# A change to a kernel

A Trainium2 kernel in raw Bass. Each change is traced through the code before it is run; then its result is given, and at the end why.

## The inputs

From the reference program:

~~~python
kernel_name = 'mk_perceiver_d1_seqx_r2_18a80c'
~~~

The reference program's inputs, by name, type and shape:

~~~text
x: float32 [4, 128, 512]
ctx_768: float32 [4, 2048, 384]
L0_xattn_Wq: float32 [512, 512]
L0_xattn_bq: float32 [512]
L0_xattn_Wk: float32 [384, 512]
L0_xattn_bk: float32 [512]
L0_xattn_Wv: float32 [384, 512]
L0_xattn_bv: float32 [512]
L0_attn_W_dq: float32 [512, 128]
L0_attn_W_uq: float32 [128, 512]
L0_attn_q_ln_g: float32 [128]
L0_attn_q_ln_b: float32 [128]
L0_attn_W_dkv: float32 [512, 128]
L0_attn_W_ukv: float32 [128, 1024]
L0_attn_kv_ln_g: float32 [128]
L0_attn_kv_ln_b: float32 [128]
L0_attn_W_o: float32 [512, 512]
L0_ffn_gate_w: float32 [16, 512]
L0_ffn_bias_e: float32 [16]
L0_ffn_up_w: float32 [16, 256, 512]
L0_ffn_down_w: float32 [16, 512, 256]
L0_ffn_shared_up: float32 [1024, 512]
L0_ffn_shared_down: float32 [512, 1024]
~~~

## The kernel

This version passes the check below. Parts that the changes do not touch are left out, as marked.

~~~python
from contextlib import ExitStack
import math
import numpy as np
import concourse.bass as bass
from concourse import mybir
P = 128
F32 = mybir.dt.float32
F32R = mybir.dt.float32r
U8 = mybir.dt.uint8
I32 = mybir.dt.int32
ALU = mybir.AluOpType
ACT = mybir.ActivationFunctionType
AX = mybir.AxisListType
SHARED_BLOCKS = 4
def layer_program(nc, x, ctx_in, ctxT_in, wqT, wkT, wv, wd, wu, woT, experts, bq, bk, bv, gate, bias_e,
                  gammas_betas, out):
    NB, S, D = x.shape
# ... lines 18 to 26 left out
    ROWS = P // DH
    HT = HEADS // ROWS
    NX = experts.shape[0]
    NE = gate.shape[2]
    NSH = NX - NE
    IC = 2
    HALF = DC * IC * P
    T = NB * S
# ... lines 35 to 52 left out
    with ExitStack() as es:
        def sb(name, shape, dt=F32):
            return es.enter_context(nc.sbuf_tensor(name, shape, dt))
        def at(name, shape, offset, dt=F32):
            return nc.alloc_sbuf_tensor_at(name, shape, dt, offset=offset)
        def f32(ap):
            return ap.bitcast(F32)
# ... lines 60 to 89 left out
        raw = sb("raw", [P, 2, 2 * HALF])
        qk_s_at = -(-nc.sbuf_base // 32) * 32
        qk_s = sb("qk_s", [P, 2, D])
        v_s = sb("v_s", [P, 2, D])
        hw_at = -(-nc.sbuf_base // 32) * 32
# ... lines 95 to 136 left out
        def wx_place(e):
            return wx_at + e * EXPERT_B
# ... lines 139 to 143 left out
        qk_h = at("qk_h", [P, TC, T], qk_at, F32R)
        qk_l = at("qk_l", [P, TC, T], qk_at + TC * T * 4, F32R)
# ... lines 146 to 148 left out
        UW = at("UW", [P, 4 * HALF], uw_at, F32R)
        DW = at("DW", [P, 4 * HALF], dw_at, F32R)
        wq_h, wq_l = UW[:, 0:2 * HALF], UW[:, 2 * HALF:4 * HALF]
# ... lines 152 to 162 left out
        def hwT(u):
            even = hwT_first if u < NB * ROWS // 2 else hwT_last
# ... lines 165 to 184 stand in the diff
        xsT = at("xsT", [P, 2, D], raw_at + NXS * D * 4)
        hs = at("hs", [P, 2, IC * P], raw_at + (NXS + 2) * D * 4)
        hsT = at("hsT", [P, 2, IC * P], raw_at + (NXS + 3) * D * 4)
        ys = at("ys", [P, NYS, D], qk_s_at)
        NC = 4
        up_copy = [at(f"up_copy{i}", [P, HALF], xT_at + i * HALF * 4) for i in range(NC)]
        down_copy = [at(f"down_copy{i}", [P, HALF], (ring_at, hw_at)[i // 2] + i % 2 * HALF * 4) for i in range(NC)]
        d3_w = at("d3_w", [P, IC, D], wx_place(0))
        yr = [[at(f"yr{b}_{i}", [P, 2, D], wx_place(1 + 2 * b + i)) for i in range(2)] for b in range(NB)]
        act3 = at("act3", [P, IC, T], wt_at)
        NL = NYS
        zeros = at("zeros", [P, D], xn_at)
        token_no = at("token_no", [P, T], ring_at + 2 * HALF * 4)
        of_token = at("of_token", [P, NL, T], raw_at, F32R)
        ys_h = at("ys_h", [P, NYS, D], qk_s_at, F32R)
        ys_l = [at(f"ys_l{i}", [P, D], (qk_s_at + NYS * D * 4, xn_at, xn_at + D * 4)[i], F32R) for i in range(NL)]
# ... lines 201 to 210 left out
        after = [qk_at + QK_B]
        def small(name, shape, dt=F32):
            o = after[0]
            after[0] += -(-math.prod(shape[1:]) // 8) * 32
            assert after[0] <= wx_place(8)
# ... lines 216 to 242 left out
        bank = [es.enter_context(nc.psum_tensor(f"bank{i}", [P, 512], F32)) for i in range(8)]
        x_in, small_in = [sem(f"x_in{b}") for b in range(NB)], sem("small_in")
        raw_in = [sem("raw_in0"), sem("raw_in1")]
# ... lines 246 to 254 left out
        u_hi, u_lo, d_hi, d_lo = sem("u_hi"), sem("u_lo"), sem("d_hi"), sem("d_lo")
# ... lines 256 to 259 left out
        cThi_ok, cTlo_ok, s_mm, s_ok, xnb_ok, w_ok, wT_mm, wT_ok, o_mm, o_ok = (sem(n) for n in (
            "cThi_ok", "cTlo_ok", "s_mm", "s_ok", "xnb_ok", "w_ok", "wT_mm", "wT_ok", "o_mm", "o_ok"))
        oT_mm, oThi_ok, oTlo_ok, att_mm, down_mm, var2_ok, rstd2_ok, cqn_ok, cqT_mm, cf_ok = (sem(n) for n in (
            "oT_mm", "oThi_ok", "oTlo_ok", "att_mm", "down_mm", "var2_ok", "rstd2_ok", "cqn_ok", "cqT_mm", "cf_ok"))
        qkv_mm, qkv_ok, hs_mm, hnb_ok, exp_ok, hrd_ok, hw_ok, hwT_mm, hwT_ok, a_mm, ahi_ok, alo_ok, wo_mm, x2_ok = (sem(n) for n in (
            "qkv_mm", "qkv_ok", "hs_mm", "hnb_ok", "exp_ok", "hrd_ok", "hw_ok", "hwT_mm", "hwT_ok", "a_mm", "ahi_ok", "alo_ok", "wo_mm", "x2_ok"))
        lg_mm, rexp_ok, sel_ok, cnt_mm, cnt_ok, ent_ok, ent_mm, idx_ok = (sem(n) for n in (
            "lg_mm", "rexp_ok", "sel_ok", "cnt_mm", "cnt_ok", "ent_ok", "ent_mm", "idx_ok"))
        up_mm, relu_ok, sq_ok, g_ok, acc_mm, base_ok, y_out = (sem(n) for n in (
            "up_mm", "relu_ok", "sq_ok", "g_ok", "acc_mm", "base_ok", "y_out"))
# ... lines 270 to 282 left out
        IN_SLOT = (2, 1)
        NSMALL = 5
        def tok(b):
            return slice(b * S, (b + 1) * S)
        LAG = 5
        POST = NCH - 1 + LAG + 1
        U_STEP = POST + 4
        UNITS = NB * ROWS
        WO_STEP = U_STEP + ROWS - 1 + 3
        STEPS = WO_STEP + NCH * (NB - 1) + 3
        B_S, B_W, B_O, B_POST, B_A = 2, 3, 4, 5, 7
        B_ACC, B_UP = (1, B_O, B_A, B_S), ((B_POST, 0), (6, B_W))
        def rows_bank(b):
# ... lines 296 to 307 stand in the diff
            return (B_S, 1)[g % 2]
        def hs_bank(u):
            return 0 if u % 2 else 6
        def batch_at(step, first):
            b, r = divmod(step - first, NCH)
            return b if r == 0 and 0 <= b < NB else None
        def unit_at(step, lag):
            u = step - U_STEP - lag
            return u if 0 <= u < UNITS else None
        order = sorted([(POST + 1 + NCH * b, "middle", b) for b in range(NB)] +
                       [(WO_STEP + 1 + NCH * b, "last", b) for b in range(NB)])
        norm_no = {(kind, b): NB + i for i, (_, kind, b) in enumerate(order)}
        def copy_no(g, q):
            return (NQ - 1) * (g - GS) + q - 1
        def place(g, q):
# ... lines 323 to 328 left out
        def _(sp):
# ... lines 330 to 346 left out
            def load_item(n, src, cols):
                sp.dma_start(raw[:, n % 2, 0:cols], src.rearrange("p c n -> p (c n)")).then_inc(raw_in[n % 2], 16)
# ... lines 349 to 371 left out
            def load_expert(e):
                n = 2 * HALF if e < NSH - 1 else HALF
                sp.dma_start(raw[:, e % 2, 0:n], experts[e, :, 0:n]).then_inc(raw_in[e % 2], 16)
            sp.wait_ge(w_lo, LO_O)
            load_expert(0)
            load_expert(1)
            def load_routed(e):
# ... lines 379 to 385 stand in the diff
                sp.wait_ge(d_lo, e + 1)
                load_expert(e + FIRST)
# ... lines 388 to 406 stand in the diff
            sp.wait_ge(zeros_out, 16 * NL)
            for i in range(NYS):
# ... lines 409 to 418 left out
        def _(pool):
# ... lines 420 to 441 left out
            for h in range(DC):
                inverse_root(h)
                pool.wait_ge(wk_hi, h + 1)
                nc.gpsimd.tensor_tensor(wk2[:, 1, h, 0:TD], raw[:, 1, h * TD:(h + 1) * TD], f32(wk2[:, 0, h, 0:TD]),
                                        ALU.subtract).then_inc(wk_lo_ok, 1)
            for step in range(1, STEPS):
# ... lines 448 to 458 left out
                if (b := batch_at(step, WO_STEP)) is not None:
# ... lines 460 to 462 left out
                    nc.gpsimd.dma_start(x_rows[tok(b), :], xn[:, n % 2, :]).then_inc(rows_out[b], 16)
# ... lines 464 to 469 left out
            pool.wait_ge(u_hi, NSH)
            nc.gpsimd.tensor_tensor(u_part(NSH - 1, 1), raw[:, 1, 0:HALF], f32(u_part(NSH - 1, 0)), ALU.subtract).then_inc(u_lo_pool, 1)
# ... lines 472 to 505 left out
        def _(act_e):
            copy = nc.scalar.copy
            def item_hi(n, dst, cols):
                act_e.wait_ge(raw_in[n % 2], 16 * (n // 2))
                copy(dst, raw[:, n % 2, 0:cols]).then_inc(w_hi, 1)
            def up_hi(e):
# ... lines 512 to 517 stand in the diff
                copy(xT_h[:, :, tok(b)], src[:, :].rearrange("p (c t) -> p c t", c=DC)).then_inc(xhi_ok, 1)
            def chunk_hi(g, t):
                if t == 0:
                    act_e.wait_ge(ctxT_at[g % RING_T], 16 * (g // RING_T + 1))
                if g >= 2 and t == 0:
                    act_e.wait_ge(s_mm, g - 1)
# ... lines 524 to 546 stand in the diff
                copy(wq_h[:, h * D:(h + 1) * D], raw[:, 0, h * D:(h + 1) * D]).then_inc(wq_hi, 1)
                copy(wk2[:, 0, h, 0:TD], raw[:, 1, h * TD:(h + 1) * TD]).then_inc(wk_hi, 1)
# ... lines 549 to 570 left out
            for step in range(1, STEPS):
                if (b := batch_at(step, WO_STEP)) is not None:
# ... lines 573 to 582 stand in the diff
                    if step < U_STEP:
                        chunk_hi(step, 2)
# ... lines 585 to 590 left out
                if (b := batch_at(step, POST)) is not None:
                    act_e.wait_ge(oT_mm, b + 1)
                    copy(oT_h, bank[B_POST][:, 0:TD]).then_inc(oThi_ok, 1)
                if U_STEP <= step < G:
# ... lines 595 to 607 left out
                if (b := batch_at(step, POST + 3)) is not None:
                    for i in (1, 0):
                        act_e.wait_ge(qkv_mm, 3 * b + 2 - i)
                        nc.scalar.activation(qk_s[:, i, :], bank[(B_S, B_POST)[i]][:], ACT.Identity,
                                             scale=(HSCALE, 1.0)[i]).then_inc(qkv_ok, 1)
                if (b := batch_at(step, WO_STEP + 1)) is not None:
                    rows_hi(norm_no["last", b], b, bank[rows_bank(b)])
# ... lines 615 to 622 stand in the diff
                    if step == DOWN_SPLIT[e]:
                        down_hi(e)
# ... lines 625 to 635 left out
                if (b := batch_at(step, POST + 1)) is not None:
                    rows_hi(norm_no["middle", b], b, bank[B_POST])
                if (b := batch_at(step, POST + 2)) is not None:
                    act_e.wait_ge(cqT_mm, b + 1)
                    act_e.wait_ge(qkv_mm, 3 * b)
                    for i in range(2):
                        last = nc.scalar.activation(cf[:, i, :], bank[B_POST][:, i * P:(i + 1) * P], ACT.Identity,
# ... lines 643 to 647 left out
                if (b := batch_at(step, NCH)) is not None:
                    chunk_weights(b, 0)
# ... lines 650 to 659 stand in the diff
                    act_e.wait_ge(hsT_mm, g - 1)
                nc.scalar.activation(hs[:, g % 2, :], bank[B_H[g % 2]][:, 0:IC * P], ACT.Relu).then_inc(hs_ok, 1)
            def group_hidden_T(g):
# ... lines 663 to 665 left out
                nc.scalar.activation(hsT[:, g % 2, :], bank[B_HT[g % 2]][:, 0:IC * P], ACT.Square).then_inc(hsT_ok, 1)
# ... lines 667 to 676 left out
            def copy_up(g, expert):
                q = NQ - 1
                if g == GS:
                    act_e.wait_ge(up_mm, IC * NSH)
# ... lines 681 to 684 left out
                copy(up_copy[place(g, q)][:], WX[:, bass.ds(expert * (2 * HALF), HALF)]).then_inc(up_third, 1)
            def copy_down(g, expert):
                q = NQ - 1
                if g == GS:
                    act_e.wait_ge(acc_mm, NSH - 1)
                if (v := last_user(g, q)) is not None:
                    act_e.wait_ge(ys_mm, v + 1)
                copy(down_copy[place(g, q)][:], WX[:, bass.ds(expert * (2 * HALF) + HALF, HALF)]).then_inc(down_third, 1)
# ... lines 693 to 707 left out
        def _(dve):
# ... lines 709 to 714 left out
            def item_lo(n, hi, lo, cols):
                dve.wait_ge(w_hi, n - W_V + 1)
                V_.tensor_tensor(lo, raw[:, n % 2, 0:cols], f32(hi), ALU.subtract).then_inc(w_lo, 1)
            def up_lo(e):
                dve.wait_ge(u_hi, e + 1)
                V_.tensor_tensor(u_part(e, 1), raw[:, e % 2, 0:HALF], f32(u_part(e, 0)), ALU.subtract).then_inc(u_lo, 1)
            def down_lo(e):
                dve.wait_ge(d_hi, e + 1)
                V_.tensor_tensor(d_part(e, 1), raw[:, e % 2, HALF:2 * HALF], f32(d_part(e, 0)), ALU.subtract).then_inc(d_lo, 1)
# ... lines 724 to 727 left out
            def normalise(n, b):
                if n >= 2:
                    dve.wait_ge(xT_mm, n - 1)
                    kind, before = order[n - 2 - NB][1:] if n - 2 >= NB else ("first", 0)
# ... lines 732 to 734 left out
                V_.tensor_scalar(xn[:, n % 2, :], res[:, b, :], mv[:, n, 0:1], rstd[:, n:n + 1],
                                 ALU.subtract, ALU.mult).then_inc(xn_ok, 1)
            def rows_lo(n, b, src):
                dve.wait_ge(xhi_ok, n + 1)
                V_.tensor_tensor(xT_l[:, :, tok(b)], src[:, :].rearrange("p (c t) -> p c t", c=DC),
                                 f32(xT_h[:, :, tok(b)]), ALU.subtract).then_inc(xlo_ok, 1)
            def mask_and_max(u, between=lambda: None):
# ... lines 742 to 747 left out
                between()
                V_.tensor_reduce(out=hnb[:, b, r * HT:(r + 1) * HT], in_=s3, op=ALU.max, axis=AX.X,
                                 negate=True).then_inc(hnb_ok, 1)
            def inverse_sums(u):
# ... lines 752 to 764 stand in the diff
                h = n // 2
                while h:
                    pairs = c[:].rearrange("p (m x) -> p m x", x=2 * h * (n + 1))
                    first, second = (pairs[:, :, o:o + h * n].rearrange("p m (i j) -> p m i j", j=n)[:, :, :, 0:h] for o in (h, h * n))
                    v_first, v_second = (flat(v).rearrange("p (m k h) -> p m k h", k=2, h=h)[:, :, k, :] for k in range(2))
                    shape = [P, NB * n // (2 * h), h, h]
                    V_.tensor_tensor(first, v_second.unsqueeze(2).to_broadcast(shape), v_first.unsqueeze(3).to_broadcast(shape), ALU.is_gt)
                    last = V_.tensor_tensor(second, v_first.unsqueeze(2).to_broadcast(shape), v_second.unsqueeze(3).to_broadcast(shape), ALU.is_ge)
# ... lines 773 to 776 left out
            def routing():
# ... lines 778 to 780 left out
                dve.wait_ge(rexp_ok, NB)
# ... lines 782 to 810 left out
            def rows_of_groups():
                counts = bank[B_A][:, NB * NE:NB * NE + NE]
# ... lines 813 to 846 left out
            def group_entries():
# ... lines 848 to 854 left out
                V_.scalar_tensor_tensor(out=to_row[:], in0=s_ent[:], scalar=1.0, in1=s_free[:],
                                        op0=ALU.subtract, op1=ALU.add).then_inc(idx_ok, 1)
# ... lines 857 to 859 left out
            def query_lo(h):
                dve.wait_ge(wq_hi, h + 1)
                V_.tensor_tensor(wq_l[:, h * D:(h + 1) * D], raw[:, 0, h * D:(h + 1) * D], f32(wq_h[:, h * D:(h + 1) * D]),
                                 ALU.subtract).then_inc(wq_lo_ok, 1)
# ... lines 864 to 872 left out
            V_.tensor_tensor(wk2[:, 1, :, TD:TDB], keys, f32(wk2[:, 0, :, TD:TDB]), ALU.subtract).then_inc(bk_ok, 1)
# ... lines 874 to 886 left out
            for d in range(DC):
                dve.wait_ge(mhi_ok, d + 1)
                V_.tensor_tensor(M2[:, 1, d, :], bank[d][:, 0:TDB], f32(M2[:, 0, d, :]), ALU.subtract).then_inc(mlo_ok, 1)
            def chunk_lo(g, t):
                dve.wait_ge(cThi_ok, TC * g + t + 1)
                V_.tensor_tensor(cT[:, g % 2, 1, t, :], ring_T[:, g % RING_T, t, :], f32(cT[:, g % 2, 0, t, :]),
                                 ALU.subtract).then_inc(cTlo_ok, 1)
# ... lines 894 to 898 left out
            for t in range(TC):
                dve.wait_ge(qkhi_ok, t + 1)
                V_.scalar_tensor_tensor(out=qk_l[:, t, :], in0=bank[4 + t][:], scalar=bias4[:, t:t + 1],
                                        in1=f32(qk_h[:, t, :]), op0=ALU.add, op1=ALU.subtract).then_inc(qklo_ok, 1)
            def small_parts():
                dve.wait_ge(small_in, 16 * NSMALL)
                link(V_.tensor_copy(gate_h[:], gate_s[:]))
                V_.tensor_tensor(gate_l[:], gate_s[:], f32(gate_h[:]), ALU.subtract).then_inc(small_ok, 1)
# ... lines 907 to 911 left out
                dve.wait_ge(c_ok, 1)
            for step in range(1, STEPS):
# ... lines 914 to 922 stand in the diff
                    if step < U_STEP:
                        chunk_lo(step, 2)
                if (b := batch_at(step, POST + 1)) is not None:
                    dve.wait_ge(att_mm, b + 1)
                    dve.wait_ge(bv_ok, 1)
                    link(V_.tensor_tensor(res[:, b, :], bank[B_POST][:], res[:, b, :], ALU.add))
# ... lines 929 to 931 left out
                if (b := batch_at(step, POST)) is not None:
                    dve.wait_ge(oThi_ok, b + 1)
                    V_.tensor_tensor(oT_l, bank[B_POST][:, 0:TD], f32(oT_h), ALU.subtract).then_inc(oTlo_ok, 1)
# ... lines 935 to 943 left out
                if (u := unit_at(step, 1)) is not None and step > G + 1 and u < UNITS - 1:
# ... lines 945 to 970 left out
                if (b := batch_at(step, POST + 2)) is not None:
                    dve.wait_ge(down_mm, b + 1)
                    for i in range(2):
                        last = V_.bn_stats(stats2[:, b, i, :], bank[B_POST][:, i * P:(i + 1) * P])
# ... lines 975 to 980 left out
                    for i in range(2):
                        last = V_.tensor_scalar(cqn[:, i * P:(i + 1) * P], bank[B_POST][:, i * P:(i + 1) * P],
                                                mv2[:, b, i, 0:1], rstd2[:, b, i:i + 1], ALU.subtract, ALU.mult)
                    last.then_inc(cqn_ok, 1)
                if (b := batch_at(step, POST + 1)) is not None:
                    rows_lo(norm_no["middle", b], b, bank[B_POST])
                if (b := batch_at(step, POST - 1)) is not None:
# ... lines 988 to 993 left out
                    V_.tensor_scalar(onorm[:], bank[B_O][:, 0:TD], xrd[:, b:b + 1], None, ALU.mult).then_inc(o_ok, 1)
                if (b := batch_at(step, WO_STEP)) is not None:
                    dve.wait_ge(wo_mm, b + 1)
# ... lines 997 to 999 left out
                if step == G + 1:
# ... lines 1001 to 1008 stand in the diff
                    if step == DOWN_SPLIT[e]:
                        down_lo(e)
            routing()
            gated_half(0, 1)
# ... lines 1013 to 1019 stand in the diff
                dve.wait_ge(xsT_mm, g + 1)
# ... lines 1021 to 1028 left out
            def copy_up(g, q, expert):
                if g == GS and q == 1:
                    dve.wait_ge(up_mm, IC * NSH)
# ... lines 1032 to 1035 left out
                V_.tensor_copy(up_copy[place(g, q)][:], WX[:, bass.ds(expert * (2 * HALF), HALF)]).then_inc(up_copied, 1)
            def copy_down(g, q, expert):
                if g == GS and q == 1:
                    dve.wait_ge(acc_mm, NSH - 1)
                if (v := last_user(g, q)) is not None:
                    dve.wait_ge(ys_mm, v + 1)
                V_.tensor_copy(down_copy[place(g, q)][:], WX[:, bass.ds(expert * (2 * HALF) + HALF, HALF)]).then_inc(down_copied, 1)
            group_rows(0)
            group_rows(1)
            dve.wait_ge(acc_mm, NSH - 1)
            for b in range(NB):
                V_.tensor_tensor(res[:, b, :], bank[B_ACC[b]][:], res[:, b, :], ALU.add).then_inc(base_ok, 1)
# ... lines 1048 to 1051 left out
            def results_lo(g):
                i = g - (NG - NL)
                dve.wait_ge(ys_ok, g + 1)
                V_.scalar_tensor_tensor(out=ys_l[i][:], in0=bank[B_Y[g % 2]][:], scalar=s_cw[:, g:g + 1],
                                        in1=f32(ys_h[:, g % NYS, :]), op0=ALU.mult, op1=ALU.subtract).then_inc(ylo_ok, 1)
# ... lines 1057 to 1086 left out
        def _(pe):
            mm = nc.tensor.matmul
            def split_mm(dst, a, b, start, stop):
                mm(dst, a[0], b[1], start=start, stop=False)
                mm(dst, a[0], b[0], start=False, stop=False)
                return mm(dst, a[1], b[0], start=False, stop=stop)
# ... lines 1093 to 1098 left out
            def queries_to_keys(h):
# ... lines 1100 to 1103 left out
                for d in range(DC):
                    o = h * D + d * P
                    last = split_mm(bank[d][:, 0:TDB], (wq_h[:, o:o + P], wq_l[:, o:o + P]), (wk2[:, 0, h, :], wk2[:, 1, h, :]),
# ... lines 1107 to 1119 left out
            for c in range(DC):
                pe.wait_ge(mlo_ok, c + 1)
                for t in range(TC):
                    last = split_mm(bank[4 + t][:], (M2[:, 0, c, t * P:(t + 1) * P], M2[:, 1, c, t * P:(t + 1) * P]),
# ... lines 1124 to 1133 left out
            def query_constants():
                for b in range(NB):
                    for c in range(DC):
# ... lines 1137 to 1143 stand in the diff
                for m in range(IC):
                    for c in range(DC):
# ... lines 1146 to 1194 stand in the diff
                if u >= 2:
                    pe.wait_ge(exp_ok, u)
# ... lines 1197 to 1202 left out
            def unit_T(u, step):
# ... lines 1204 to 1206 left out
                elif u >= 1:
                    pe.wait_ge(hwT_ok, u)
                for j in range(HT):
# ... lines 1210 to 1215 stand in the diff
                if 0 <= g < G:
                    b, c = divmod(g, NCH)
# ... lines 1218 to 1220 left out
                    elif g >= 1:
# ... lines 1222 to 1226 left out
                if (b := batch_at(step, POST)) is not None:
                    pe.wait_ge(o_ok, b + 1)
                    if b >= 1:
                        pe.wait_ge(qkv_ok, 3 * b - 1)
                    for t in range(TC):
                        last = nc.tensor.transpose(bank[B_POST][:, t * P:(t + 1) * P], onorm[:, t * P:(t + 1) * P], ident[:])
                    last.then_inc(oT_mm, 1)
                g = step - 1
                if 0 <= g < G:
# ... lines 1236 to 1239 left out
                    elif g >= 2:
# ... lines 1241 to 1243 left out
                    for t in range(TC):
                        last = split_mm(bank[s_bank(g)][:], (qk_h[:, t, tok(b)], qk_l[:, t, tok(b)]),
# ... lines 1246 to 1259 left out
                if (b := batch_at(step, POST + 3)) is not None:
                    pe.wait_ge(cf_ok, b + 1)
                    pe.wait_ge(wu_in, 16)
                    for i in (1, 0):
# ... lines 1264 to 1267 left out
                        for j in range(HT):
                            last = mm(bank[(B_S, B_POST)[i]][:, j * P:(j + 1) * P], wu_s[:, i * D + j * P:i * D + (j + 1) * P],
                                      cf[:, i, :], start=True, stop=True)
                        last.then_inc(qkv_mm, 1)
                if (b := batch_at(step, WO_STEP + 1)) is not None:
                    if b == 1:
                        pe.wait_ge(rexp_ok, b)
                    elif b >= 2:
                        pe.wait_ge(x2_ok, b + 1)
                    rows_T(norm_no["last", b], bank[rows_bank(b)])
                if (b := batch_at(step, WO_STEP)) is not None:
# ... lines 1279 to 1282 left out
                    else:
                        pe.wait_ge(rexp_ok, b)
                    for j in range(HT):
                        last = split_mm(bank[B_S][:], (aT(b, 0)[:, j * P:(j + 1) * P], aT(b, 1)[:, j * P:(j + 1) * P]),
                                        (wo_w[:, 0, j * D:(j + 1) * D], wo_w[:, 1, j * D:(j + 1) * D]), j == 0, j == HT - 1)
                    last.then_inc(wo_mm, 1)
# ... lines 1289 to 1291 left out
                if 0 <= g < G:
# ... lines 1293 to 1295 left out
                    if c == 0 and b >= 1:
                        pe.wait_ge(o_ok, b)
                    for k in range(KT):
# ... lines 1299 to 1306 stand in the diff
                    pe.wait_ge(qkv_ok, 3 * b + 3)
                    if b >= 1:
                        pe.wait_ge(alo_ok, b)
                    for j in range(HT):
                        for r in range(ROWS):
                            h = j * ROWS + r
# ... lines 1313 to 1318 stand in the diff
                    for t in range(TC):
                        last = split_mm(bank[B_POST][:], (oT_h[:, t * P:(t + 1) * P], oT_l[:, t * P:(t + 1) * P]),
                                        (wv_w[:, 0, t * D:(t + 1) * D], wv_w[:, 1, t * D:(t + 1) * D]), t == 0, t == TC - 1)
                    last.then_inc(att_mm, 1)
                if (b := batch_at(step, POST + 1)) is not None:
                    rows_T(norm_no["middle", b], bank[B_POST])
                if (b := batch_at(step, POST + 2)) is not None:
                    pe.wait_ge(cqn_ok, b + 1)
                    for i in range(2):
                        last = nc.tensor.transpose(bank[B_POST][:, i * P:(i + 1) * P], cqn[:, i * P:(i + 1) * P], ident[:])
# ... lines 1329 to 1332 left out
                if (b := batch_at(step, WO_STEP + 2)) is not None:
                    pe.wait_ge(xlo_ok, norm_no["last", b] + 1)
                    for c in range(DC):
# ... lines 1336 to 1352 stand in the diff
                pe.wait_ge(alo_ok, NB)
                sel = r_sel[:].rearrange("p b e -> p (b e)")
                mm(bank[B_A][:, 0:NB * NE], upper[:], sel, start=True, stop=False)
                for j in range(1, NB):
                    mm(bank[B_A][:, j * NE:NB * NE], ones[:, 0:1].to_broadcast([P, P]), sel[:, 0:(NB - j) * NE], start=False, stop=j == NB - 1)
                for b in range(NB):
                    last = mm(bank[B_A][:, NB * NE:(NB + 1) * NE], ones[:, 0:1].to_broadcast([P, P]), sel[:, b * NE:(b + 1) * NE], start=b == 0, stop=b == NB - 1)
# ... lines 1360 to 1381 stand in the diff
                    pe.wait_ge(xsT_ok, g - 1)
                for c in range(DC):
                    last = nc.tensor.transpose(bank[B_XT[g % 2]][:, c * P:(c + 1) * P], xs[:, g % NXS, c * P:(c + 1) * P], ident[:])
                last.then_inc(xsT_mm, 1)
            first = {}
            def first_of(g):
                d = NQ * (g - GS)
                first[g] = nc.values_load(slot_expert[0:1, d:d + 1], engines=[mybir.EngineType.PE], min_val=0, max_val=NE - 1)
            def group_up(g):
# ... lines 1391 to 1396 left out
                if g < 2:
                    pe.wait_ge(relu_ok, IC * NSH)
                else:
                    pe.wait_ge(hs_ok, g - 1)
                for c in range(DC):
                    for q in range(NQ):
# ... lines 1403 to 1405 left out
                        elif q == 0:
                            w = WX[:, bass.ds(first[g] * (2 * HALF) + o, IC * P)]
                        else:
                            w = up_copy[place(g, q)][:, o:o + IC * P]
# ... lines 1410 to 1421 left out
            def group_down(g):
# ... lines 1423 to 1430 left out
                for m in range(IC):
                    for q in range(NQ):
# ... lines 1433 to 1435 left out
                        elif q == 0:
                            w = WX[:, bass.ds(first[g] * (2 * HALF) + o, D)]
                        else:
                            w = down_copy[place(g, q)][:, m * D:(m + 1) * D]
# ... lines 1440 to 1446 stand in the diff
                    group_up(g)
                if GS <= g + 1 < NG:
# ... lines 1449 to 1451 left out
                if g + 2 < NG:
                    group_rows_T(g + 2)
                if g >= 2:
                    group_down(g - 2)
# ... lines 1456 to 1462 stand in the diff
                    mm(bank[B_END[b]][:], act3[:, m, tok(b)], d3_w[:, m, :], start=m == 0, stop=False)
                for i in range(NL):
                    pe.wait_ge(ylo_ok, i + 1)
                    mm(bank[B_END[b]][:], of_token[:, i, tok(b)], ys_h[:, (NG - NL + i) % NYS, :], start=False, stop=False)
                    last = mm(bank[B_END[b]][:], of_token[:, i, tok(b)], ys_l[i][:], start=False, stop=i == NL - 1)
                last.then_inc(end_mm, 1)
def kernel(**inputs):
# ... lines 1470 to 1476 left out
    inner = up_w.shape[1]
    shared_up = a["L0_ffn_shared_up"].reshape(SHARED_BLOCKS, inner, D)
    shared_down = a["L0_ffn_shared_down"].reshape(D, SHARED_BLOCKS, inner).transpose(1, 0, 2)
# ... lines 1480 to 1482 left out
    ups = ups.reshape(n, D // P, P, inner).transpose(0, 2, 1, 3).reshape(n, P, -1)
    downs = downs.reshape(n, inner // P, P, D).transpose(0, 2, 1, 3).reshape(n, P, -1)
# ... lines 1485 to 1487 left out
    arrays = {
# ... lines 1489 to 1491 left out
        "wqT": rows(a["L0_xattn_Wq"].T),
# ... lines 1493 to 1512 left out
~~~

## The check

Each version is built for the chip and then run in the instruction-level simulator with its race detector on. The run must end, and the outputs must be finite and agree with the reference within bounds. A version can fail by a data race, a semaphore race, a deadlock, NaN or inf, wrong values, a read of memory that it has not written, or a refusal by the build. The simulator fills memory that was never written with NaN and refuses most reads of bytes that still belong to an earlier tile.

## Change 1, to the kernel above

~~~diff
--- before.py
+++ after.py
@@ -165,20 +165,19 @@
             return (even, hwT_odd)[u % 2][:, u % ROWS // 2, :]
         def aT(b, i):
             return (aT_first if b < NB // 2 else aT_last)[:, i, :]
-        u_w = [[UW[:, (2 * p + i) * HALF:(2 * p + i + 1) * HALF] for i in range(2)] for p in range(2)]
-        uw2 = [at(f"uw2_{i}", [P, 2, HALF], wx_place((3, 6)[i]), F32R) for i in range(2)]
-        d_w = [at(f"d_w{e}", [P, 2, HALF], wx_place((8, 15, 14)[e]), F32R) for e in range(NSH - 1)]
+        HB = NSH - 1
+        u_w = [at(f"u_w{e}", [P, 2, HALF], wx_place((6, 12, 3, 4)[e]), F32R) for e in range(NSH)]
+        d_w = [at(f"d_w{e}", [P, 2, HALF], wx_place((8, 15, 14)[e]), F32R) for e in range(HB)]
         act = at("act", [P, 2, IC, T], ring_at)
         gh = at("gh", [P, 2, IC, T], wx_place(9), F32R)
         gl = at("gl", [P, 2, IC, T], wx_place(5), F32R)
-        gh2 = at("gh2", [P, 2, IC, T], hw_at, F32R)
-        gl2 = at("gl2", [P, 2, IC, T], qk_s_at, F32R)
+        gh2, gl2 = (at(n, [P, IC, T], wx_place(13) + i * HALF * 2 * 2, F32R) for i, n in enumerate(("gh2", "gl2")))
         def u_part(e, i):
-            return u_w[e][i] if e < 2 else uw2[e - 2][:, i, :]
+            return u_w[e][:, i, :]
         def d_part(e, i):
             return d_w[e][:, i, :]
-        def inner(first, second, e, m):
-            return (first if e < 2 else second)[:, e % 2, m, :]
+        def inner(first, second, e):
+            return first[:, e, :, :] if e < 2 else second[:]
         WX = at("WX", [P, NE * 2 * HALF], wx_at)
         NXS, NYS = 4, 3
         xs = at("xs", [P, NXS, D], raw_at)
@@ -296,12 +295,13 @@
             return 1 if b < NB // 2 else B_S
         FIRST = 2
         HT_TOK = T // 2
-        UP_SPLIT, DOWN_SPLIT = (25, 26), (28, 30)
-        UP_STEP = ((26, 27), (28, 28))
-        DOWN_STEP = ((30, 31), (31, 32))
+        UP_SPLIT, DOWN_SPLIT = (21, 25, 27), (22, 24, 28)
+        UP_STEP = ((25, 26), (26, 27), (28, 29))
+        SQUARE_STEP, GATED_STEP = (27, 28, 31), (28, 29, 32)
+        DOWN_STEP = ((29, 30), (31, 31), (33, 33))
         B_XT, B_H, B_HT, B_Y = (0, B_POST), (6, B_W), (1, B_O), (B_A, B_S)
         def half_bank(e, h):
-            return B_UP[e][0] if h else B_POST
+            return ((B_O, B_POST, B_POST), (B_POST, 6, 0))[h][e]
         def half(h):
             return slice(h * HT_TOK, (h + 1) * HT_TOK)
         def s_bank(g):
@@ -379,7 +379,7 @@
                 o = e * 2 * HALF
                 sp.dma_start(WX[:, o:o + 2 * HALF], experts[NSH + e]).then_inc(wx_in[e // NQ], 16)
             sp.wait_ge(o_mm, G)
-            for e in (0, 1, 2, 4):
+            for e in (0, 1, 2):
                 load_routed(e)
             for e in range(FIRST):
                 sp.wait_ge(u_lo, e + 1)
@@ -388,19 +388,20 @@
             sp.wait_ge(wo_mm, NB)
             load_routed(10)
             load_routed(11)
-            sp.wait_ge(up_mm, 2 * FIRST)
-            load_routed(12)
-            load_routed(13)
-            sp.wait_ge(up_mm, IC * FIRST + IC)
-            load_routed(3)
+            for e, place in enumerate((6, 12, 3)):
+                sp.wait_ge(up_mm, HB + e + 1)
+                load_routed(place)
             sp.wait_ge(up_mm, IC * NSH)
-            load_routed(6)
+            load_routed(4)
+            sp.wait_ge(acc_mm, 1)
+            load_routed(8)
             sp.wait_ge(idx_ok, 1)
             load_routed(7)
-            sp.wait_ge(acc_mm, FIRST)
-            for e in (5, 9, 8, 15):
+            sp.wait_ge(acc_mm, 2)
+            for e in (5, 9, 15):
                 load_routed(e)
-            sp.wait_ge(acc_mm, FIRST + 1)
+            sp.wait_ge(acc_mm, HB)
+            load_routed(13)
             load_routed(14)
             sp.wait_ge(hs_up, NG)
             sp.dma_start(d3_w[:].rearrange("p m d -> p (m d)"), experts[NSH - 1, :, HALF:2 * HALF]).then_inc(d3_in, 16)
@@ -512,6 +513,11 @@
                 act_e.wait_ge(raw_in[e % 2], (e // 2 + IN_SLOT[e % 2] + 1) * 16)
                 copy(u_part(e, 0), raw[:, e % 2, 0:HALF]).then_inc(u_hi, 1)
             def down_hi(e):
+                act_e.wait_ge(raw_in[e % 2], (e // 2 + IN_SLOT[e % 2] + 1) * 16)
+                if e == 0:
+                    act_e.wait_ge(att_mm, NB)
+                elif e == 1:
+                    act_e.wait_ge(wo_mm, NB // 2)
                 copy(d_part(e, 0), raw[:, e % 2, HALF:2 * HALF]).then_inc(d_hi, 1)
             def rows_hi(n, b, src):
                 act_e.wait_ge(xT_mm, n + 1)
@@ -524,23 +530,22 @@
                 copy(cT[:, g % 2, 0, t, :], ring_T[:, g % RING_T, t, :]).then_inc(cThi_ok, 1)
             def squares(e):
                 for m in range(IC):
+                    k = 2 * HB + m + 1
                     a = act[:, e % 2, m, :]
-                    act_e.wait_ge(up_mm, IC * e + m + 1)
-                    act_e.wait_ge(g_ok, FIRST + e % 2 + 1)
+                    act_e.wait_ge(up_mm, k)
+                    act_e.wait_ge(g_ok, HB + e % 2 + 1)
                     nc.scalar.activation(a, bank[B_UP[e % 2][m]][:], ACT.Relu).then_inc(relu_ok, 1)
-                    act_e.wait_ge(relu_ok, IC * e + m + 1)
-                    if e == NSH - 1:
-                        nc.scalar.activation(act3[:, m, :], a, ACT.Square).then_inc(sq_ok, 1)
-                    else:
-                        nc.scalar.activation(inner(gh, gh2, e, m), a, ACT.Square)
-                        nc.scalar.activation(a, a, ACT.Square).then_inc(sq_ok, 1)
+                    act_e.wait_ge(relu_ok, k)
+                    nc.scalar.activation(act3[:, m, :], a, ACT.Square).then_inc(sq_ok, 1)
             def squares_half(e, h):
-                k = FIRST * h + e + 1
-                a = act[:, e, :, half(h)]
+                k = HB * h + e + 1
+                a = act[:, e % 2, :, half(h)]
                 act_e.wait_ge(up_mm, k)
+                if e >= 2:
+                    act_e.wait_ge(g_ok, HB * h + e % 2 + 1)
                 nc.scalar.activation(a, bank[half_bank(e, h)][:].rearrange("p (m t) -> p m t", m=IC), ACT.Relu).then_inc(relu_ok, 1)
                 act_e.wait_ge(relu_ok, k)
-                nc.scalar.activation(gh[:, e, :, half(h)], a, ACT.Square)
+                nc.scalar.activation(inner(gh, gh2, e)[:, :, half(h)], a, ACT.Square)
                 nc.scalar.activation(a, a, ACT.Square).then_inc(sq_ok, 1)
             def query_key_hi(h):
                 act_e.wait_ge(wqk_in[h], 32)
@@ -573,10 +578,7 @@
                     act_e.wait_ge(a_mm, b + 1)
                     copy(aT(b, 0), bank[B_A][:]).then_inc(ahi_ok, 1)
                     if b == NB - 1:
-                        for e in range(FIRST, NSH):
-                            up_hi(e)
-                            if e < NSH - 1:
-                                down_hi(e)
+                        up_hi(NSH - 1)
                 if step < G:
                     chunk_hi(step, 0)
                     chunk_hi(step, 1)
@@ -615,8 +617,8 @@
                 if step == G + 1:
                     act_e.wait_ge(s_mm, G)
                     item_hi(W_O, wo_w[:, 0, :], DC * D)
-                for e in range(FIRST):
-                    if step == UP_STEP[e][1] + 1:
+                for e in range(HB):
+                    if step == SQUARE_STEP[e]:
                         squares_half(e, 0)
                     if step == UP_SPLIT[e]:
                         up_hi(e)
@@ -650,10 +652,9 @@
                 if (b := batch_at(step, WO_STEP + 2)) is not None:
                     act_e.wait_ge(lg_mm, b + 1)
                     nc.scalar.activation(r_exp[:, b, :], bank[rows_bank(b)][:, 0:NE], ACT.Exp, scale=-1.0).then_inc(rexp_ok, 1)
-            for e in range(FIRST):
+            for e in range(HB):
                 squares_half(e, 1)
-            for e in range(FIRST, NSH):
-                squares(e)
+            squares(NSH - 1)
             def group_hidden(g):
                 act_e.wait_ge(hs_up, g + 1)
                 if g >= 2:
@@ -752,13 +753,10 @@
                 b, r = divmod(u, ROWS)
                 dve.wait_ge(exp_ok, u + 1)
                 V_.reciprocal(hrd[:, b, r * HT:(r + 1) * HT], hden[:, b, r * HT:(r + 1) * HT]).then_inc(hrd_ok, 1)
-            def gated(e):
-                for m in range(IC):
-                    dve.wait_ge(sq_ok, IC * e + m + 1)
-                    V_.tensor_tensor(inner(gl, gl2, e, m), act[:, e % 2, m, :], f32(inner(gh, gh2, e, m)), ALU.subtract).then_inc(g_ok, 1)
             def gated_half(e, h):
-                dve.wait_ge(sq_ok, FIRST * h + e + 1)
-                V_.tensor_tensor(gl[:, e, :, half(h)], act[:, e, :, half(h)], f32(gh[:, e, :, half(h)]), ALU.subtract).then_inc(g_ok, 1)
+                dve.wait_ge(sq_ok, HB * h + e + 1)
+                V_.tensor_tensor(inner(gl, gl2, e)[:, :, half(h)], act[:, e % 2, :, half(h)], f32(inner(gh, gh2, e)[:, :, half(h)]),
+                                 ALU.subtract).then_inc(g_ok, 1)
             def flat(t):
                 return t[:].rearrange("p b e -> p (b e)")
             def ranks(dst, c, v, n):
@@ -914,9 +912,6 @@
                 if (b := batch_at(step, WO_STEP)) is not None:
                     dve.wait_ge(ahi_ok, b + 1)
                     V_.tensor_tensor(aT(b, 1), bank[B_A][:], f32(aT(b, 0)), ALU.subtract).then_inc(alo_ok, 1)
-                    if b == NB - 1:
-                        up_lo(FIRST)
-                        down_lo(FIRST)
                 if step < G:
                     chunk_lo(step, 0)
                     chunk_lo(step, 1)
@@ -1001,8 +996,8 @@
                     item_lo(W_O, wo_w[:, 0, :], wo_w[:, 1, :], DC * D)
                 if unit_at(step, 0) == UNITS - 1:
                     inverse_sums(UNITS - 1)
-                for e in range(FIRST):
-                    if step == UP_STEP[e][1] + 2:
+                for e in range(HB):
+                    if step == GATED_STEP[e]:
                         gated_half(e, 0)
                     if step == UP_SPLIT[e]:
                         up_lo(e)
@@ -1013,7 +1008,7 @@
             weights()
             rows_of_groups()
             gated_half(1, 1)
-            gated(FIRST)
+            gated_half(2, 1)
             slot_experts()
             group_entries()
             def group_rows(g):
@@ -1137,7 +1132,7 @@
                         mm(bank[3][:, 2 * b:2 * b + 2], xT_h[:, c, tok(b)], M2[:, :, c, TD], start=c == 0, stop=False)
                         last = mm(bank[3][:, 2 * b:2 * b + 2], xT_l[:, c, tok(b)], M2[:, :, c, TD], start=False, stop=c == DC - 1)
                 last.then_inc(c_mm, 1)
-            def up(e, between=None):
+            def up(e):
                 pe.wait_ge(u_lo, min(e + 1, NSH - 1))
                 if e == NSH - 1:
                     pe.wait_ge(u_lo_pool, 1)
@@ -1146,49 +1141,43 @@
                         o = c * IC * P + m * P
                         last = split_mm(bank[B_UP[e % 2][m]][:], (u_part(e, 0)[:, o:o + P], u_part(e, 1)[:, o:o + P]),
                                         (xT_h[:, c, :], xT_l[:, c, :]), c == 0, c == DC - 1)
-                        if between is not None and m == 0 and c == 1:
-                            between()
                     last.then_inc(up_mm, 1)
             def down_tile(e, b, first=False, final=False):
                 for m in range(IC):
                     o = m * D
-                    last = split_mm(bank[B_ACC[b]][:], (inner(gh, gh2, e, m)[:, tok(b)], inner(gl, gl2, e, m)[:, tok(b)]),
+                    last = split_mm(bank[B_ACC[b]][:], (inner(gh, gh2, e)[:, m, tok(b)], inner(gl, gl2, e)[:, m, tok(b)]),
                                     (d_part(e, 0)[:, o:o + D], d_part(e, 1)[:, o:o + D]), first and m == 0, final and m == IC - 1)
                 return last
-            def down(e, between, final=False):
-                pe.wait_ge(d_lo, e + 1)
-                pe.wait_ge(g_ok, IC * (e + 1))
-                for b in range(NB):
-                    if b == NB - 1:
-                        between()
-                    last = down_tile(e, b, final=final)
-                last.then_inc(acc_mm, 1)
             def up_half(e, h, m):
                 pe.wait_ge(u_lo, e + 1)
                 for c in range(DC):
                     o = c * IC * P + m * P
                     last = split_mm(bank[half_bank(e, h)][:, m * HT_TOK:(m + 1) * HT_TOK],
-                                    (u_w[e][0][:, o:o + P], u_w[e][1][:, o:o + P]),
+                                    (u_part(e, 0)[:, o:o + P], u_part(e, 1)[:, o:o + P]),
                                     (xT_h[:, c, half(h)], xT_l[:, c, half(h)]), c == 0, c == DC - 1)
                 if m == IC - 1:
                     last.then_inc(up_mm, 1)
-            def first_experts(step):
-                for e in range(FIRST):
+            def first_ups(step, late=False):
+                for e in range(HB):
                     for m in range(IC):
-                        if step == UP_STEP[e][m]:
+                        if step == UP_STEP[e][m] and late == (e > 0):
                             pe.wait_ge(xlo_ok, norm_no["last", 1] + 1)
                             if e == 0:
+                                pe.wait_ge(o_ok, NB)
+                            elif e == 1:
                                 pe.wait_ge(qkv_ok, 3 * NB - 1)
                             else:
                                 pe.wait_ge(relu_ok, e)
                             up_half(e, 0, m)
+            def first_downs(step):
+                for e in range(HB):
                     for b in range(2):
                         if step == DOWN_STEP[e][b]:
                             pe.wait_ge(d_lo, e + 1)
                             pe.wait_ge(g_ok, e + 1)
                             if e == 0:
                                 pe.wait_ge(rexp_ok, 2)
-                            down_tile(e, b, first=e == 0)
+                            down_tile(e, b, first=e == 0, final=e == HB - 1)
             def pair_scores(u):
                 b, r = divmod(u, ROWS)
                 pe.wait_ge(qkv_ok, 3 * b + 2)
@@ -1210,6 +1199,7 @@
                     last = nc.tensor.transpose(bank[B_W][:, j * P:(j + 1) * P], hw[:, u % 2, j * P:(j + 1) * P], ident[:])
                 last.then_inc(hwT_mm, 1)
             for step in range(1, STEPS):
+                first_ups(step)
                 if (u := unit_at(step, 0)) is not None and u % 2 == 0:
                     pair_scores(u)
                 g = step - LAG
@@ -1299,8 +1289,7 @@
                         last = mm(bank[B_O][:, 0:TD], wT[:, g % 2, k * P:(k + 1) * P], ring[:, g % RING, k, :],
                                   start=(c == 0 and k == 0), stop=(c == NCH - 1 and k == KT - 1))
                     last.then_inc(o_mm, 1)
-                if step <= U_STEP + UNITS + 1:
-                    first_experts(step)
+                first_ups(step, late=True)
                 if (u := unit_at(step, 2)) is not None and u % ROWS == ROWS - 1:
                     b = u // ROWS
                     pe.wait_ge(hwT_ok, u + 1)
@@ -1313,6 +1302,7 @@
                             last = mm(bank[B_A][r * DH:(r + 1) * DH, j * P:(j + 1) * P], v_s[:, b % 2, h * DH:(h + 1) * DH],
                                       hwT(b * ROWS + r)[:, j * P:(j + 1) * P], start=True, stop=True)
                     last.then_inc(a_mm, 1)
+                first_downs(step)
                 if (b := batch_at(step, POST)) is not None:
                     pe.wait_ge(w_lo, LO_V)
                     pe.wait_ge(oTlo_ok, b + 1)
@@ -1336,17 +1326,12 @@
                         last = split_mm(bank[rows_bank(b)][:, 0:NE], (xT_h[:, c, tok(b)], xT_l[:, c, tok(b)]),
                                         (gate_h[:, c, :], gate_l[:, c, :]), c == 0, c == DC - 1)
                     last.then_inc(lg_mm, 1)
-                if step > U_STEP + UNITS + 1:
-                    first_experts(step)
-            for e in range(FIRST):
-                pe.wait_ge(relu_ok, FIRST)
-                for m in range(IC):
-                    up_half(e, 1, m)
-            pe.wait_ge(rexp_ok, NB)
-            def down_half(e):
-                pe.wait_ge(g_ok, FIRST + e + 1)
+            def down_half(e, between=None):
+                pe.wait_ge(g_ok, HB + e + 1)
                 for b in (2, 3):
-                    last = down_tile(e, b, first=e == 0)
+                    if b == 3 and between is not None:
+                        between()
+                    last = down_tile(e, b, first=e == 0, final=e == HB - 1)
                 last.then_inc(acc_mm, 1)
             def counts():
                 pe.wait_ge(sel_ok, 1)
@@ -1360,22 +1345,27 @@
                 last.then_inc(cnt_mm, 1)
             def entries():
                 pe.wait_ge(ent_ok, 1)
-                pe.wait_ge(relu_ok, IC * FIRST + 1)
+                pe.wait_ge(relu_ok, HB + 1)
                 for q in range(NK):
                     last = mm(bank[B_POST][:, 0:2 * NG], in_row[:, q, :], in_group[:, q, :], start=q == 0, stop=q == NK - 1)
                 last.then_inc(ent_mm, 1)
-            pe.wait_ge(relu_ok, FIRST + 1)
-            up(2, counts)
-            pe.wait_ge(relu_ok, FIRST + 2)
-            up(3)
+            pe.wait_ge(relu_ok, HB)
+            for e in range(HB):
+                for m in range(IC):
+                    up_half(e, 1, m)
+                    if e == HB - 1 and m == 0:
+                        counts()
+            pe.wait_ge(relu_ok, HB + 2)
+            up(NSH - 1)
+            pe.wait_ge(rexp_ok, NB)
             pe.wait_ge(cnt_ok, 1)
+            down_half(0)
             entries()
-            down_half(0)
             down_half(1)
             def group_rows_T(g):
                 pe.wait_ge(xs_in[g % NXS], 16 * (g // NXS + 1))
                 if g == 0:
-                    pe.wait_ge(relu_ok, IC * FIRST + 2)
+                    pe.wait_ge(relu_ok, 2 * HB)
                 elif g == 1:
                     pe.wait_ge(idx_ok, 1)
                 else:
@@ -1440,7 +1430,7 @@
                         last = mm(bank[B_Y[g % 2]][q * SLOT:(q + 1) * SLOT, :],
                                   hsT[:, g % 2, m * P + q * SLOT:m * P + (q + 1) * SLOT], w, start=m == 0, stop=m == IC - 1)
                 last.then_inc(ys_mm, 1)
-            down(2, lambda: group_rows_T(0), final=True)
+            down_half(2, lambda: group_rows_T(0))
             group_rows_T(1)
             for g in range(NG + 2):
                 if g < NG:
@@ -1456,7 +1446,7 @@
             pe.wait_ge(xsT_ok, NG)
             pe.wait_ge(hs_ok, NG)
             pe.wait_ge(d3_in, 16)
-            pe.wait_ge(sq_ok, FIRST * 2 + IC * (NSH - FIRST))
+            pe.wait_ge(sq_ok, 2 * HB + IC)
             pe.wait_ge(token_ok, NL)
             for b in range(NB):
                 for m in range(IC):
~~~

### Trace

1. The hunks, in order.
- Buffers: `u_w[e]` moves to places 6, 12, 3, 4; `d_w` stays at 8, 15, 14; `gh2`/`gl2` share place 13; `inner` returns a whole expert.
- Constants: three half-experts (`HB`), new step tables and `half_bank`.
- SP: new guards and order for the routed loads.
- ACT: `down_hi` gets waits; `squares` serves expert 3 only; `squares_half` takes e=2; `up_hi(NSH-1)` alone remains at the last WO step; tail loops change.
- DVE: `gated` goes, `gated_half` serves three experts; the lo splits of expert 2 move to earlier steps of the step loop.
- PE: `first_ups`/`first_downs` replace `first_experts`; `down` goes; the tail is reordered; the expression for the final `sq_ok` count changes.

2. Sizes. `half_bank` viewed as `p (m t)` with m=2 over 512 columns gives `HT_TOK`=256, T=512. `res` against a full bank gives D=512, so DC=4, HALF=1024, and one place of 2*HALF floats is 8192 B. `u_w[e]`, `d_w[e]`, `gh`, `gl` are 8192 B each, one place. `gh2` is 2*512*4=4096 B, and `i * HALF * 2 * 2` is 4096, so the pair fills place 13 exactly. No two new buffers overlap.

3. Steps. The constants 25 to 33 fit NCH=4 and ROWS=4, although those lines are left out: G=16, POST=9, U_STEP=13, UNITS=16, WO_STEP=19, STEPS=34. WO batches fall at 19, 23, 27, 31, and `a_mm` of the last batch at step 30. `DOWN_STEP` reaches 33, inside `range(1, STEPS)`.

4. Does every routed expert load once, after its place is free? The list is 0, 1, 2, 10, 11, 6, 12, 3, 4, 8, 7, 5, 9, 15, 13, 14: sixteen. `up_mm` runs 1..3 for first halves and 4..6 for second halves, so `up_mm, HB + e + 1` frees places 6, 12, 3 after `up_half(e, 1, ·)`. Place 4 waits for 8. Place 8 waits for `acc_mm` 1, places 5, 9, 15 for 2, places 13 and 14 for 3. `down_half(2)` reads only 13 and 14, so 5 and 9 are dead at 2.

5. Counts. `up_mm` 6+2=8=IC*NSH; `relu_ok` 8; `sq_ok` 8=`2 * HB + IC`; `acc_mm` 3=NSH-1. `g_ok` is six, by DVE order (0,0),(1,0),(2,0),(0,1),(1,1),(2,1). `u_lo` is three plus `u_lo_pool`, matching `min(e + 1, NSH - 1)`.

6. Is `act` overwritten too soon? `squares_half(2, 0)` waits `g_ok` 1, the read of expert 0's first half. `squares_half(2, 1)` waits 4, gated (0,1). `squares(3)` writes `act[:, 1]` after `HB + 1 + 1`=5, gated (1,1). Each half is covered.

7. Bank 4 holds expert 0's first half and is also `B_ACC[1]`. At steps 25/26 PE waits `o_ok, NB`, so the last DVE read of `bank[B_O]` is done. `down_tile(0, 1)` writes bank 4 at 30 after `g_ok` 1, which follows gated, squares and the relu read. That closes it.

8. Bank 5: expert 1 waits `qkv_ok, 3 * NB - 1`=11, the i=1 activation of batch 3 (`qkv_mm, 3 * b + 2 - i` orders i=1 first). Expert 2 waits `relu_ok, e`=2. In the tail `relu_ok, HB` frees it for `up_half(0, 1)`, and `entries` waits `relu_ok, HB + 1`.

9. Banks 6 and 0 take the second halves of experts 1 and 2. Their last score users are units 14 and 15. PE has passed `pe.wait_ge(hwT_ok, u + 1)` for u=15 before `a_mm`, which follows those units' softmax. `up(3)` needs banks 6 and 3: `relu_ok` 5 covers bank 6, and `hwT_ok` 16 covers bank 3. `group_rows_T(0)` enters bank 0 after `2 * HB`=6, the relu of (2,1).

10. Accumulation. `first=e == 0` starts banks 1 and 4 at 29/30. Experts 1 and 2 follow at 31 and 33 with stop on e=2. `rexp_ok, 2` releases bank 1 from logits, and later logits use `B_S`. Within `up_half`, m=0 finishes before m=1 starts in the same bank. The skill page on PSUM says that a start clears `has_written` bits, not data, so the finished columns survive. For b=2 and 3, `cnt_ok` and `rexp_ok, NB` precede `down_half(0)` in banks 7 and 2.

11. Does the step loop deadlock? At step 28 PE's late `up_half(2, 0, 0)` waits `relu_ok` 2, from ACT's `squares_half(1, 0)` at 28. That needs `up_mm` 2 from PE step 27; ACT's `rows_hi` before it needs `rows_T`, which PE issues earlier in step 28. At 33 PE waits `g_ok` 3 from DVE step 32, fed by ACT step 31 and `up_mm` 3 of step 29. No cycle appears.

12. Does the tail deadlock? All three second halves run after `relu_ok` 3, with `counts` inside the third. DVE `routing()` supplies `sel_ok` without the new work, then gated (0,1) needs `up_mm` 4 and ACT. Relu (2,1) needs `g_ok` 4, before the counts are consumed. `entries` precedes `group_rows_T(0)`, whose gather needs `idx_ok`. The chain moves forward.

13. Raw slots. `load_expert(2)` waits `u_lo` 1 and `d_lo` 1 (steps 21, 22), then expert 3 waits both at 2 (steps 24, 25). ACT waits 64 on `raw_in[0]` for expert 2, loaded by then. `down_hi(1)` before `up_hi(1)` is safe because both wait on the same load.

14. Earlier contents of the places. Place 6 was formerly first written at step 31, now at 21. Smalls start after `qk_at + QK_B` and end by place 8. The passing code wrote place 6 before routing finished, so live smalls lie outside it. If qk lies there, ACT passed `act_e.wait_ge(s_mm, G)` at 17. Place 3 at 27 follows `oT_mm` 4, hence `o_mm` G. Places 8 and 15 get `att_mm` 4 and `wo_mm` 2.

15. Place 14 is now written at 28 by `down_hi(2)`, without a wait of its own, where it used to follow `a_mm` 4. Does `hwT_odd` or `hwT_last` sit there, read until 30? The placement lines are left out, so this remains open. The same code shows `aT_last` cannot be there, since the former write did not await `wo_mm` 4.

16. `gh2` at place 13 is written at 31, after `a_mm` 4. `gl2` follows at 32 behind `sq_ok` 3. Both are written under their own names before `down_tile(2, ·)` reads them behind `g_ok` 3 or 6. Operands remain F32R through the same subtract and Square forms, in SBUF.

17. Weighing: every printed bank, count, guard and load order closes. The riskiest closed access is `up_half(0, 0, ·)` in bank 4, closed by `pe.wait_ge(o_ok, NB)` and the later `g_ok` 1. The remaining danger is an unseen tenant of place 14 or 3, which would be a data race. The forecast is a pass.

Verdict before the run: it passes the check (chance of passing: 70 in 100).

### Result

The version passed the check. It also gave the right result on a Trainium2 chip.

## Why change 1 passed

A near version failed with a data race:

~~~text
RaceCondition: Single-core race (core 0)
READ(raw) without proper synchronization with prior op WRITE(raw) that updates raw_in1 to 32, but this READ only waited on raw_in1 >= 16. The prior op is SDMA packets on HWDGE queue of SP (qSPDynamicHW) engines 0,1,2,3,4,5,6,7,8,9,10,11,12,13,14,15 (#56 on engine 0).
Prior Instruction I-249 :  SP DMACopy out=[dt.float32@raw_set+2048:[[4096, 128], [1, 2048]]] in=[dt.float32@in_experts_set+262144:[[2048, 128], [1, 2048]]] queue=qSPDynamicHW mode=Copy oob_is_err=True cce_op=AluOpType.bypass single_packet=False ant_dge_precooked=True  update:S[raw_in1]+=16
[cut]
~~~

From that version to this one:

~~~diff
--- before.py
+++ after.py
@@ -514,4 +514,5 @@
                 copy(u_part(e, 0), raw[:, e % 2, 0:HALF]).then_inc(u_hi, 1)
             def down_hi(e):
+                act_e.wait_ge(raw_in[e % 2], (e // 2 + IN_SLOT[e % 2] + 1) * 16)
                 if e == 0:
                     act_e.wait_ge(att_mm, NB)
~~~

The place that the near version broke is expert 1's raw slot. `UP_SPLIT, DOWN_SPLIT = (21, 25, 27), (22, 24, 28)` makes ACT call `down_hi(1)` at step 24, before `up_hi(1)` at 25. In the earlier kernel the steps were (25, 26) and (28, 30), and expert 2, the only later expert with a `down_hi`, called `up_hi(e)` just before `down_hi(e)`. There the wait inside `up_hi`, earlier on the same queue, protected the copy.

The changed `down_hi` has its own `act_e.wait_ge(raw_in[e % 2], (e // 2 + IN_SLOT[e % 2] + 1) * 16)`. For e=1 that is (0 + 1 + 1) * 16 = 32.

The near version lacks only this line. Its message names a write that takes `raw_in1` to 32 and a read that waited only for 16. I-249 copies 2048 columns from element 262144 = 128 * 2048, which is expert 1 into slot 1. The reading instruction is cut off; likely it is `down_hi(1)`'s copy. Experts 0 and 2 still call `up_hi` first (21 before 22, 27 before 28).

The rule comes from the message and the DMA skill page: in this kernel a read of DMA data must come after a wait for that transfer's full increment, by its own engine or by an engine it has waited for.

The trace in hindsight. The forecast was right. Step 13 decided it: `down_hi(1)` precedes `up_hi(1)` and is safe because both wait on the same load. Step 17 still ranked bank 4 as the riskiest access.

Step 8 is false in "=11, the i=1 activation of batch 3": by `for i in (1, 0)` and the `qkv_mm` waits, i=1 brings `qkv_ok` to 10 and i=0 to 11, so the wait covers both.

Step 3 derived constants from partly left-out lines. Step 14 inferred where the smalls lie, and step 15 left the tenant of place 14 open; those placement lines are not printed. The pass shows no race there in the simulator, and the chip run gave the right result.

To carry over. When a step table is retimed so that one of two consumers of a loaded buffer moves ahead of the other, check that a wait for that load's full semaphore count still comes before the new first consumer.
